# A change to a kernel

A Trainium2 kernel in raw Bass. Each change is traced through the code before it is run; then its result is given, and at the end why.

## The inputs

From the reference program:

~~~python
kernel_name = 'mk_flamingo_gated_d4_seqx_r8_20a6da'
~~~

The reference program's inputs, by name, type and shape:

~~~text
x: float32 [4, 256, 256]
ctx_1024: float32 [4, 256, 128]
fside_BxS2xS2_0: float32 [4, 256, 256]
g_xattn: float32 [4]
g_ffn: float32 [4]
L0_xattn_Wq: float32 [128, 128]
L0_xattn_bq: float32 [128]
L0_xattn_Wk: float32 [128, 128]
L0_xattn_bk: float32 [128]
L0_ffn_gate_W_packed: int32 [2048, 128]
L0_ffn_gate_scales: float32 [2048, 8]
L0_ffn_up_W_packed: int32 [2048, 128]
L0_ffn_up_scales: float32 [2048, 8]
L0_ffn_down_W_packed: int32 [256, 1024]
L0_ffn_down_scales: float32 [256, 64]
L1_ffn_Wr: float32 [16, 256]
L1_ffn_bias: float32 [16]
L1_ffn_Wg: float32 [16, 256, 128]
L1_ffn_Wu: float32 [16, 256, 128]
L1_ffn_Wd: float32 [16, 128, 256]
L1_ffn_sWg: float32 [256, 128]
L1_ffn_sWu: float32 [256, 128]
L1_ffn_sWd: float32 [128, 256]
L2_xattn_Wq: float32 [256, 256]
L2_xattn_bq: float32 [256]
L2_xattn_Wk: float32 [128, 256]
L2_xattn_bk: float32 [256]
L2_xattn_Wv: float32 [128, 256]
L2_xattn_bv: float32 [256]
L2_xattn_Wkv_dca: float32 [128, 512]
L2_xattn_bkv_dca: float32 [512]
L2_xattn_qn_w: float32 [16]
L2_xattn_qn_b: float32 [16]
L2_xattn_kn_w: float32 [16]
L2_xattn_kn_b: float32 [16]
L2_xattn_kn_dca_w: float32 [16]
L2_xattn_kn_dca_b: float32 [16]
L2_xattn_Wo: float32 [256, 256]
L2_xattn_bo: float32 [256]
L2_ffn_ln_w: float32 [256]
L2_ffn_ln_b: float32 [256]
L2_ffn_W1: float32 [1024, 256]
L2_ffn_b1: float32 [1024]
L2_ffn_W2: float32 [256, 1024]
L2_ffn_b2: float32 [256]
L3_xattn_in_proj_w: float32 [256, 128]
L3_xattn_conv_w: float32 [256, 1, 4]
L3_xattn_conv_b: float32 [256]
L3_xattn_x_proj_w: float32 [40, 256]
L3_xattn_dt_proj_w: float32 [256, 8]
L3_xattn_dt_proj_b: float32 [256]
L3_xattn_A_log: float32 [256, 16]
L3_xattn_D: float32 [256]
L3_ffn_gate_w: float32 [8, 256]
L3_ffn_gate_proj: float32 [8, 176, 256]
L3_ffn_up_proj: float32 [8, 176, 256]
L3_ffn_down_proj: float32 [8, 256, 176]
~~~

## The kernel

This version passes the check below. Parts that the changes do not touch are left out, as marked.

~~~python
from contextlib import ExitStack
import concourse.bass as bass
from concourse import mybir
P = 128
B, S, D, C = 4, 256, 256, 128
T = B * S
NT = T // P
KD = D // P
HALF = T // 2
TPH = HALF // P
LN_EPS = 1e-5
ROUND = 12582912.0
# ... lines 13 to 23 left out
class Steps:
    def __init__(self, eng, sem):
        self.eng, self.sem, self.n = eng, sem, 0
    def mark(self, ins):
        ins.then_inc(self.sem, 1)
        self.n += 1
    def settle(self):
        self.eng.wait_ge(self.sem, self.n)
# ... lines 32 to 34 left out
def build(nc, a, out):
    with ExitStack() as ctx:
        def sb(name, shape, dt=F32):
            return ctx.enter_context(nc.sbuf_tensor(name, shape, dt))
        s_out = ctx.enter_context(nc.semaphore("out_stored"))
        held = []
        def sem(name):
            held.append(nc.alloc_semaphore(name=name))
            return held[-1]
# ... lines 44 to 49 left out
        ps = ctx.enter_context(nc.psum_tensor("ps", [P, 8, 512], F32))
# ... lines 51 to 54 left out
        ctxT = sb("ctxT", [P, T])
        yssm = sb("yssm", [P, KD, T])
        ident = sb("ident", [P, P])
        identb = sb("identb", [P, P], BF16)
        iota = sb("iota", [P, P])
        pcol = sb("pcol", [P, 1])
        cnt1 = sb("cnt1", [P, P])
        tri, ones = sb("tri", [P, P], BF16), sb("ones", [P, P], BF16)
        tg = sb("tg", [P, 8])
# ... lines 64 to 69 stand in the diff
        g8 = sb("g8", [P, 8])
        rt3, rt7 = sb("rt3", [P, KD, 16]), sb("rt7", [P, KD, 8])
        h_rows = nc.dram_tensor("h_rows", (T, D), F32).ap()
        y_rows = nc.dram_tensor("y_rows", (31 * P, D), F32).ap()
        bias3 = sb("bias3", [P, 16])
        WORDS_B = WORDS_C = 13056
        low = ExitStack()
        regB = low.enter_context(nc.sbuf_tensor("regB", [P, WORDS_B], F32))
        high = ExitStack()
        regC = high.enter_context(nc.sbuf_tensor("regC", [P, WORDS_C], F32, side="right"))
        class Arena:
            def __init__(self, *regs):
                self.regs = [[r, 0, r.shape[1]] for r in regs]
            def take(self, shape, dt=F32):
                n = 1
                for s in shape:
                    n *= s
                words = n if dt in (F32, I32, U32) else (n + 1) // 2
                words = (words + 7) // 8 * 8
                for r in self.regs:
                    if r[1] + words <= r[2]:
                        v = r[0][:, r[1]:r[1] + (n if dt in (F32, I32, U32) else n // 2)]
                        r[1] += words
                        break
                else:
                    raise ValueError(f"arena full for {shape}: {[(q[1], q[2]) for q in self.regs]}")
                if dt != F32:
                    v = v.bitcast(dt)
                if len(shape) > 1:
                    names = "abcde"[:len(shape)]
                    v = v.rearrange(f"p ({' '.join(names)}) -> p {' '.join(names)}",
                                    **{k: s for k, s in zip(names[1:], shape[1:])})
                return v
# ... lines 103 to 127 left out
        def turn_on_tensor(pe, src, bank0, s_src, src_at, s_turned, dst_psum=None, idn=None, after=None):
# ... lines 129 to 139 left out
        def turned(bank, pt=None):
# ... lines 141 to 146 left out
        def load_packed(sp, s_pk):
            for i, nm in enumerate(("gate", "up", "down")):
                sp.dma_start(raw[i], a[f"L0_{nm}_pk"]).then_inc(s_pk[i], 16)
                for g in range(8):
                    sp.dma_start(scl[i][16 * g:16 * g + 16, :],
                                 a[f"L0_{nm}_sc"][g, :].partition_broadcast(16)).then_inc(s_pk[i], 16)
# ... lines 153 to 171 left out
        def stage0():
# ... lines 173 to 179 left out
            s_c, s_x, s_in = sem("s0_context"), sem("s0_x"), sem("s0_constants")
            s_var, s_sd, s_h = sem("s0_var"), sem("s0_sd"), sem("s0_h")
            s_proj, s_qk, s_en, s_mx = sem("s0_proj"), sem("s0_qk"), sem("s0_en"), sem("s0_mx")
            s_exp, s_att, s_hTp, s_hT = sem("s0_exp"), sem("s0_att"), sem("s0_hTp"), sem("s0_hT")
            s_pk = [sem(f"s0_pk{i}") for i in range(3)]
            s_aTp, s_aT, s_mix, s_v = sem("s0_aTp"), sem("s0_aT"), sem("s0_mix"), sem("s0_v")
            s_tg = sem("s0_gates")
            with nc.Block("stage0") as block:
                @block.sync
                def _(sp):
# ... lines 190 to 194 left out
                    sp.dma_start(g8[:, 0:4], a["g_xattn"].partition_broadcast(P)).then_inc(s_in, 16)
                    sp.dma_start(g8[:, 4:8], a["g_ffn"].partition_broadcast(P)).then_inc(s_in, 16)
                    load_packed(sp, s_pk)
                @block.scalar
                def _(act):
# ... lines 200 to 212 left out
                    for i in range(NT // 2):
                        act.wait_ge(s_hTp, i + 1)
                        nc.scalar.copy(hT[:, :, i * 2 * P:(i + 1) * 2 * P], turned(i)).then_inc(s_hT, 1)
# ... lines 216 to 243 left out
                def _(dve):
# ... lines 245 to 265 left out
                    for b in range(B):
# ... lines 267 to 269 left out
                                                       tg[:, 0:1], xb, ALU.mult, ALU.add)
                    dequant_on_vector(dve, v, dq, s_pk, range(2, 6))
        NST, DTR, TAPS = 16, 8, 4
        NBC = 2 * NST
        arS = Arena(regC)
# ... lines 275 to 280 stand in the diff
             0.0118477560374, -0.0067441046525, 0.00401169096238, -0.00325434358357, 0.00198669635839)
        LDEG = len(L) - 1
        def stage1():
            ar = Arena(regC[:, arS.regs[0][1]:])
            gel = ar.take([2, HALF])
            itm = ar.take([2, HALF])
            HB = B // 2
            RD = 6
            arB, arP = Arena(regB, ar.regs[0][0][:, ar.regs[0][1]:]), Arena(regB)
            dA = arB.take([RD, KD, HB, S])
            dBu, hs = arB.take([KD, HALF]), arB.take([KD, HALF])
            hc = arB.take([2, KD, HALF])
            LP = S + TAPS - 1
            xpad = arP.take([KD, B, LP])
            sA, sB = arP.take([T]), arP.take([T])
            zpos = arP.take([KD, T])
            bcf = arP.take([T])
            in_w = arB.take([KD * P])
            xp_w = arB.take([KD, 3 * NBC + DTR])
            dt_w = arB.take([D])
# ... lines 301 to 306 stand in the diff
                sem("s1_" + n) for n in ("brow", "crow", "bu", "dA", "ready", "scan", "hc", "y"))
# ... lines 308 to 314 stand in the diff
            unit_of = [SCAN0 + g * (LAST - SCAN0) // NGR for g in range(NGR)]
            def groups_at(u):
                return [g for g in range(NGR) if unit_of[g] == u]
            def half(v, k, hf):
                return v[:, k, hf * HALF:(hf + 1) * HALF]
            pair = ps[:, 6:8, :].rearrange("p b n -> p (b n)")
            with nc.Block("stage1") as block:
                @block.sync
                def _(sp):
# ... lines 324 to 329 stand in the diff
                        hf, n = divmod(g, NST)
                        if g == 0:
                            act.wait_ge(s_ready, 1)
                        if g >= RD:
                            act.wait_ge(s_scan, g - RD + 1)
                        for k in range(KD):
                            src = half(dt, k, hf).rearrange("p (b l) -> p b l", b=HB)[:, :, 1:S]
                            nc.scalar.activation(dA[:, g % RD, k, :, 1:S], src, ACT.Exp,
                                                 scale=alog[:, k, n:n + 1]).then_inc(s_dA, 1)
                    def step_exponent(k):
                        act.wait_ge(s_pre, k + 1)
                        w = (sA, sB)[k]
                        nc.scalar.activation(w, pair, ACT.Abs, bias=cw[:, k, TAPS + 1:TAPS + 2]).then_inc(s_e, 1)
                        act.wait_ge(s_e, k + 1)
                        nc.scalar.activation(dt[:, k, :], w, ACT.Exp, scale=-1.0).then_inc(s_dt, 1)
                    norm_on_scalar(act, s_var, s_sd)
                    for k in range(KD):
                        act.wait_ge(s_xi, k + 1)
                        nc.scalar.copy(xpad[:, k, :, TAPS - 1:LP], pair.rearrange("p (b l) -> p b l", b=B)).then_inc(s_xc, 1)
                    for i in range(NT // 2):
                        act.wait_ge(s_hTp, i + 1)
                        nc.scalar.copy(hT[:, :, i * 2 * P:(i + 1) * 2 * P], turned(2 + i)).then_inc(s_hT, 1)
# ... lines 352 to 355 left out
                    for u in range(0, NU, 2):
                        for w in (u, u + 1):
                            act.wait_ge(s_gu, w + 1)
                            if w >= 2:
                                act.wait_ge(s_itm, w - 1)
                            nc.scalar.activation(gel[:, w % 2, :], ps[:, 2 + 2 * (w % 2), :],
# ... lines 362 to 367 stand in the diff
                            due = [g for g in range(NGR) if unit_of[g] <= u + 3]
                            for g in due[issued:]:
                                decays(g)
                            issued = len(due)
                @block.tensor
                def _(pe):
                    def row(g, j):
                        hf, n = divmod(g, NST)
# ... lines 376 to 383 left out
                    def project_context(k):
                        if k >= 1:
                            pe.wait_ge(s_xc, k)
                        for hf in range(2):
                            m = nc.tensor.matmul(ps[:, 6 + hf, :], in_w[:, k * P:(k + 1) * P],
                                                 ctxT[:, hf * HALF:(hf + 1) * HALF], start=True, stop=True)
                        m.then_inc(s_xi, 1)
                    def project_bc():
                        pe.wait_ge(s_z, KD)
                        for hf in range(2):
                            for k in range(KD):
                                m = nc.tensor.matmul(ps[0:3 * NBC + DTR, 6 + hf, :], xp_w[:, k, :],
                                                     half(u_ssm, k, hf), start=k == 0, stop=k == KD - 1)
# ... lines 397 to 402 stand in the diff
                        for hf in range(2):
                            m = nc.tensor.matmul(ps[:, 6 + hf, :], dt_w[dtr, k * P:(k + 1) * P],
                                                 dtl[dtr, hf * HALF:(hf + 1) * HALF], start=True, stop=True)
                        m.then_inc(s_pre, 1)
                    pe.wait_ge(s_w, 96)
# ... lines 408 to 452 left out
                def _(dve):
# ... lines 454 to 467 left out
                    def split_rows_1():
                        dve.wait_ge(s_xp, 1)
# ... lines 470 to 473 left out
                    def split_rows_2():
# ... lines 475 to 479 left out
                        dve.sem_inc(s_bcs, 1)
                    def softplus(k, part):
# ... lines 482 to 489 left out
                            v.link(nc.vector.tensor_tensor(w, w, q, ALU.mult))
                        for c in {0: (8, ), 1: (7, 6, 5, 4), 2: (3, 2, 1)}[part]:
                            v.link(nc.vector.scalar_tensor_tensor(w, w, L[c], q, ALU.add, ALU.mult))
                        if part == 2:
                            v.link(nc.vector.scalar_tensor_tensor(w, w, L[0], t, ALU.add, ALU.mult))
# ... lines 495 to 500 stand in the diff
                    convolve(0)
                    convolve(1)
                    def add_half(hf):
                        dve.wait_ge(s_down, NHC * (hf + 1))
# ... lines 505 to 509 left out
                    def scan_group(g):
# ... lines 511 to 515 left out
                        dve.sem_inc(s_bu, 1)
# ... lines 517 to 521 left out
                        dve.sem_inc(s_scan, 1)
# ... lines 523 to 535 left out
                    for u in range(NU):
# ... lines 537 to 546 left out
                        elif u < SCAN0:
                            softplus(*divmod(u - SP, 3))
                            if u == SCAN0 - 1:
                                v.link(nc.vector.memset(dA[:, :, :, :, 0:1].rearrange("p a b c d -> p (a b c) d"), 0.0))
                                dve.sem_inc(s_ready, 1)
# ... lines 552 to 562 left out
                def _(pool):
                    for g in range(NGR):
# ... lines 565 to 571 left out
                        nc.gpsimd.dma_start(y, hc[:, g % 2], accum_op=ALU.add).then_inc(s_y, 16)
                    pool.wait_ge(s_y, 16 * NGR)
        QEPS, QMAX = 1e-6, 127.0
        def stage2():
# ... lines 576 to 594 left out
            (s_var, s_sd, s_h, s_hTp, s_hT, s_fs, s_v, s_am, s_s, s_xs, s_xsP, s_q, s_qP, s_qT, s_mm, s_rowP, s_row,
             s_gus, s_sil, s_am2, s_s2, s_as, s_asP, s_q2, s_q2P, s_q2T, s_mm2, s_row2P, s_row2, s_tokx, s_tokw, s_rec, s_sc) = (
                sem("s2_" + n) for n in ("var sd h hTp hT fs v am s xs xsP q qP qT mm rowP row gus sil am2 s2 as asP q2 "
# ... lines 598 to 604 left out
            with nc.Block("stage2") as block:
# ... lines 606 to 610 left out
                def _(act):
                    norm_on_scalar(act, s_var, s_sd)
                    for i in range(4):
                        act.wait_ge(s_hTp, i + 1)
                        nc.scalar.copy(hT[:, :, i * 2 * P:(i + 1) * 2 * P], turned(i)).then_inc(s_hT, 1)
                    act.wait_ge(s_am, 1)
                    nc.scalar.activation(am[:, 3, :], am[:, 2, :], ACT.Sqrt).then_inc(s_s, 1)
                    def scale_rows(r, src, tk, q):
                        act.wait_ge(s_rec, r + 1)
                        for t in range(NT // 2, NT):
                            nc.scalar.activation(q[:, t, :], src[:, t, :], ACT.Copy,
                                                 scale=tk[:, 2, t:t + 1]).then_inc(s_sc, 1)
                    for j in range(2):
                        scale_rows(j, feature_rows(j), tok[:, j], q1[:, j])
                    for j, dst in enumerate((xqT, wqT)):
                        for i in range(4):
                            act.wait_ge(s_qP, 4 * j + i + 1)
                            nc.scalar.copy(dst[:, :, i * 2 * P:(i + 1) * 2 * P], turned(4 * j + i, psb)).then_inc(s_qT, 1)
                        if j == 0:
                            act.wait_ge(s_rowP, 1)
                            nc.scalar.copy(rows[:, 0, :], ps[:, 0:2, :].rearrange("p b n -> p (b n)")).then_inc(s_row, 1)
# ... lines 632 to 637 left out
                    for j, dst in enumerate((aqT, dqT)):
                        act.wait_ge(s_q2P, j + 1)
                        nc.scalar.copy(dst, psb[:, 4 + j, 0:T]).then_inc(s_q2T, 1)
                        if j == 0:
                            act.wait_ge(s_row2P, 1)
                            nc.scalar.copy(rows[:, 1, :], ps[:, 6:8, :].rearrange("p b n -> p (b n)")).then_inc(s_row2, 1)
                @block.tensor
                def _(pe):
                    turn_on_tensor(pe, h, 0, s_h, lambda t: t + 1, s_hTp)
                    def turn_back(src, bank0, sem_src, at):
                        pe.wait_ge(sem_src, at)
# ... lines 649 to 703 left out
                def _(dve):
                    v = Steps(dve, s_v)
                    norm_on_vector(dve, v, s_var, s_sd, s_h)
                    def channel_scales(m, s_ready, s_root):
                        v.link(nc.vector.tensor_scalar(m[:, 0:2, :], m[:, 0:2, :], QEPS, None, ALU.max))
                        v.link(nc.vector.reciprocal(m[:, 1, :], m[:, 1, :]))
                        nc.vector.tensor_tensor(m[:, 2, :], m[:, 0, :], m[:, 1, :], ALU.mult).then_inc(s_ready, 1)
# ... lines 711 to 713 left out
                    def row_scales(tk, amax_src, s_ready=None):
# ... lines 715 to 717 left out
                        if s_ready is not None:
                            nc.vector.tensor_copy(tk[:, 0, :], tk[:, 1, :]).then_inc(s_ready, 1)
# ... lines 720 to 754 left out
                    dve.sem_inc(s_gus, 1)
# ... lines 756 to 761 left out
                    nc.vector.tensor_tensor(tiles(wd2, S), tiles(ctxT[:, :], S),
                                            am2[:, 2, :].unsqueeze(2).broadcast_to([P, B, S]), ALU.mult).then_inc(s_as, 1)
# ... lines 764 to 780 left out
        def stage6():
            ar = Arena(regC)
            sil, gated = ar.take([NT, D]), ar.take([NT, D])
            s_var, s_sd, s_h, s_sil, s_gt, s_gP, s_v = (sem("s6_" + n) for n in ("var sd h sil gt gP v").split())
# ... lines 785 to 825 left out
        def load_w3(sp):
# ... lines 827 to 833 left out
            sp.dma_start(bias3[:, :], a["L1_bias"].partition_broadcast(P)).then_inc(s_w3, 16)
# ... lines 835 to 851 left out
        def mx_limit(dst, tmp, am, s_done):
            nc.vector.tensor_tensor(dst, tmp, mx_wide(am, 2, tmp.shape[1]), ALU.min).then_inc(s_done, 1)
# ... lines 854 to 860 left out
        QW = 2 * FF * KD // NQ5
# ... lines 862 to 864 left out
        def quantize_w5(dve, v, u, raw5, wq5, tmp5, am5, s_wq):
            piece, step = divmod(u - 2, 2)
            if not 0 <= piece < NQ5:
                return
            part = lambda w: blocks(w.rearrange("p j n -> p (j n)")[:, piece * QW:(piece + 1) * QW])
# ... lines 870 to 894 left out
        def moe_stage(tag, E, NC, W, router, gate_col, s_weights, loads, ar, parts, sel_name,
# ... lines 896 to 905 left out
            if with_w5:
                raw5, wq5, tmp5, am5 = ar.take([2, KD * FF]), ar.take([2, KD * FF], BF16), ar.take([QW]), ar.take([3, QW // BLK])
                s_wq, s_wqT = sem(f"{tag}_wq"), sem(f"{tag}_wqT")
            (s_var, s_sd, s_h, s_hTp, s_hT, s_v, s_lg, s_ein, s_exp, s_comb, s_cTp, s_cT, s_gu, s_gel, s_itm, s_down,
             s_add, s_tw, s_hL, s_wH, s_wL, s_sl, s_sel, s_zero) = (sem(f"{tag}_" + n) for n in (
# ... lines 911 to 916 left out
            with nc.Block(tag) as block:
# ... lines 918 to 929 left out
                def _(act):
                    def high_part(u):
# ... lines 932 to 935 left out
                        nc.scalar.copy(wP[HI][:, u % RING, :], W[:, u % NC, :]).then_inc(s_wH, 1)
# ... lines 937 to 939 left out
                    for i in range(NT // 2):
                        act.wait_ge(s_hTp, i + 1)
                        nc.scalar.copy(hT[:, :, i * 2 * P:(i + 1) * 2 * P], turned(2 + i)).then_inc(s_hT, 1)
                    act.wait_ge(s_ein, 1)
                    if shared:
                        nc.scalar.activation(ex, lg, ACT.Exp).then_inc(s_exp, 1)
                    else:
                        nc.scalar.activation(col[:, 1, :], col[:, 0, :], ACT.Exp).then_inc(s_exp, 1)
# ... lines 948 to 955 left out
                    nc.scalar.copy(cS[0:KC, :], ps[0:KC, 6:8, :].rearrange("p b n -> p (b n)")).then_inc(s_cT, 1)
# ... lines 957 to 1109 left out
        def sparse_moe(tag, E, F, NB, W, WE, router, gate_col, s_weights, loads, ar, shared=False, bias=None,
# ... lines 1111 to 1115 left out
            NG, NY = 4, 4
# ... lines 1117 to 1142 left out
            if with_w5:
                raw5, wq5, tmp5, am5 = ar.take([2, KD * FF]), ar.take([2, KD * FF], BF16), ar.take([QW]), ar.take([3, QW // BLK])
                s_wq, s_wqT = sem(f"{tag}_wq"), sem(f"{tag}_wqT")
            NS = NT if shared else 0
            (s_var, s_sd, s_h, s_hTp, s_hT, s_v, s_lg, s_ein, s_exp, s_hrow, s_unit, s_both, s_rank, s_tokr, s_ohr, s_inv, s_eb, s_rid,
             s_xTp, s_xT, s_gu, s_sil, s_itm, s_iTp, s_iT, s_y, s_yo, s_x) = (sem(f"{tag}_" + n) for n in (
                 "var sd h hTp hT v lg ein exp hrow unit both rank tokr ohr inv eb rid "
                 "xTp xT gu sil itm iTp iT y yo x").split())
            s_got = [sem(f"{tag}_got{i}") for i in range(NG)]
            s_st = [sem(f"{tag}_stored{i}") for i in range(NY)]
            s_yk = [sem(f"{tag}_yk{i}") for i in range(NT)]
            over = lambda v: v.unsqueeze(2).broadcast_to([P, NT, E])
            xrows = out.rearrange("b (h p) d -> p (b h) d", p=P)
            with nc.Block(tag) as block:
# ... lines 1157 to 1174 left out
                def _(pool):
                    pool.wait_ge(s_hrow, 32)
                    pool.wait_ge(s_rid, 1)
                    for b in range(NB):
                        if b >= NG:
                            pool.wait_ge(s_xTp, b - NG + 1)
                        nc.gpsimd.indirect_dma_start(xg[:, b % NG, :], None, h_rows,
                                                     bass.IndirectOffsetOnAxis(rowid[:, b:b + 1], 0)).then_inc(s_got[b % NG], 16)
# ... lines 1183 to 1192 left out
                def _(act):
                    norm_on_scalar(act, s_var, s_sd)
                    for i in range(NT // 2):
                        act.wait_ge(s_hTp, i + 1)
                        nc.scalar.copy(hT[:, :, i * 2 * P:(i + 1) * 2 * P], turned(2 + i)).then_inc(s_hT, 1)
                    act.wait_ge(s_ein, 1)
                    if shared:
                        nc.scalar.activation(ex, lg, ACT.Exp).then_inc(s_exp, 1)
                    else:
                        nc.scalar.activation(col[:, 1, :], col[:, 0, :], ACT.Exp).then_inc(s_exp, 1)
# ... lines 1203 to 1223 left out
                def _(pe):
# ... lines 1225 to 1249 left out
                    def turn_rows(u):
                        pe.wait_ge(s_got[u % NG], 16 * (u // NG + 1))
# ... lines 1252 to 1287 left out
                    at = {}
# ... lines 1289 to 1430 left out
        NH, HD, NDCA = 16, 16, 16
        HPAD = 2 * HD
        SCALE4, EPS4 = HD ** -0.5, 1e-6
        NMAIN = S - NDCA
        VW = 2 * (HD + 1)
        HC, KS, KA = 64, 3 * HD, 3 * HD + 4
        HPB = P // HC
        NBLK = NH // HPB
        def stage4(k4T, q4T, regD):
            ar = Arena(regA, regD, regC)
            qpad, kpad = ar.take([2, 2, NH, HC]), ar.take([2, 2, NH, HC])
# ... lines 1442 to 1467 stand in the diff
            NHB = B * NH
            NSET, NVB = 2 + 8 + 4, 4
            TK, TQ, MAX0, TM = 0, 2, 4, 13
            def flat(v):
                return v.rearrange("p a b -> p (a b)")
            with nc.Block("stage4") as block:
                @block.sync
                def _(sp):
                    sp.dma_start(wkv, a["q4_wkv"]).then_inc(s_wk, 16)
                    sp.dma_start(wdca, a["q4_wdca"]).then_inc(s_wk, 16)
                    sp.dma_start(mask, a["q4_mask"]).then_inc(s_w, 16)
                    sp.dma_start(wq, a["q4_wq"]).then_inc(s_w, 16)
                    row = lambda nm: a[nm].partition_broadcast(P)
                    sp.dma_start(bkv[:, 0, :], row("q4_bkv")).then_inc(s_w, 16)
                    sp.dma_start(bkv[0:NMAIN - P, 1, :], a["q4_bkv"].partition_broadcast(NMAIN - P)).then_inc(s_w, 16)
                    sp.dma_start(bkv[NMAIN - P:P, 1, :], a["q4_bdca"].partition_broadcast(NDCA)).then_inc(s_w, 16)
                    sp.dma_start(bq, row("q4_bq")).then_inc(s_w, 16)
                    sp.dma_start(bo, row("q4_bo")).then_inc(s_w, 16)
                    sp.dma_start(qn, row("q4_qn")).then_inc(s_w, 16)
                    sp.dma_start(kn[:, 0], row("q4_kn")).then_inc(s_w, 16)
# ... lines 1488 to 1493 stand in the diff
                    nc.gpsimd.tensor_copy(ctxm[:, :, 0:NMAIN - P], c[:, :, 0:NMAIN - P]).then_inc(s_ctx, 1)
                    nc.gpsimd.memset(ctxm[:, :, NMAIN - P:P], 0.0).then_inc(s_ctx, 1)
                    nc.gpsimd.memset(ctxd[:, :, 0:NMAIN - P], 0.0).then_inc(s_ctx, 1)
                    nc.gpsimd.tensor_copy(ctxd[:, :, NMAIN - P:P], c[:, :, NMAIN - P:P]).then_inc(s_ctx, 1)
                    for v_ in (qpad, kpad):
# ... lines 1499 to 1511 left out
                    def add_biases(b):
                        for t in (2 * b, 2 * b + 1):
                            pool.wait_ge(s_kve, t + 1)
                            nc.gpsimd.tensor_tensor(kv[:, t, :], kv[:, t, :], bkv[:, t % 2, :], ALU.add).then_inc(s_kb, 1)
                        pool.wait_ge(s_qe, b + 1)
                        nc.gpsimd.tensor_tensor(q[:, 2 * b:2 * b + 2, :], q[:, 2 * b:2 * b + 2, :],
                                                bq.unsqueeze(1).broadcast_to([P, 2, D]), ALU.add).then_inc(s_kb, 1)
                    def place_values(b):
                        pool.wait_ge(s_kb, 3 * (b + 1))
                        for t in (2 * b, 2 * b + 1):
                            for j in range(2):
                                mk = mask[:, t % 2, j:j + 1]
                                src = kv[:, t, :].rearrange("p (g d) -> p g d", d=HPAD)[:, :, HD:HPAD]
                                c0 = j * (HD + 1)
                                nc.gpsimd.tensor_scalar(vaug[:, t, :, c0:c0 + HD], src, mk, None,
                                                        ALU.mult).then_inc(s_va, 1)
                    add_biases(0)
                    add_biases(1)
                    place_values(0)
                    add_biases(2)
# ... lines 1532 to 1537 stand in the diff
                    def keep_kv(t):
                        act.wait_ge(s_kv, t + 1)
                        nc.scalar.copy(kv[:, t, :], ps[:, t % 4, :]).then_inc(s_kve, 1)
                    def keep_q(b):
                        act.wait_ge(s_q, b + 1)
                        nc.scalar.copy(flat(q[:, 2 * b:2 * b + 2, :]), ps[:, 4 + b, :]).then_inc(s_qe, 1)
                    def squares(b):
                        act.wait_ge(s_sqi, 2 * b + 2)
                        for i, src in enumerate((kview, groups(q))):
                            nc.scalar.activation(sq[:, i, :].rearrange("p (g d) -> p g d", d=HD),
                                                 src[:, NG * b:NG * (b + 1), :], ACT.Square).then_inc(s_sq, 1)
                    def roots(b):
                        act.wait_ge(s_qv, b + 1)
                        nc.scalar.activation(dev[:, b], st[:, 0], ACT.Sqrt).then_inc(s_qs, 1)
                    keep_kv(0)
                    keep_kv(1)
                    for i in range(NT // 2):
                        act.wait_ge(s_hTp, i + 1)
                        nc.scalar.copy(hT[:, :, i * 2 * P:(i + 1) * 2 * P], turned(4 + i)).then_inc(s_hT, 1)
# ... lines 1557 to 1565 left out
                    def evacuate(b, i, hf):
                        act.wait_ge(s_T, 3 * b + i + 1)
                        if i == 0 and b >= 2:
                            act.wait_ge(s_pv, NH // 2 * (b - 1))
                        dst = (k4T, q4T, q4T)[i]
                        blks = slice(hf * NBLK // 2, (hf + 1) * NBLK // 2)
                        nc.scalar.copy(flat(dst[:, b % 2, blks]), flat(ps[:, 2 * hf:2 * hf + 2, :])).then_inc(s_Te, 1)
                    def exponent(n):
                        act.wait_ge(s_s2, n + 1)
                        if n >= 4:
                            act.wait_ge(s_pv, n // 2 - 1)
                        nc.scalar.activation(prob[:, n % 4, :], ps[:, 4 + n % 2, :], ACT.Exp, scale=SCALE4).then_inc(s_p, 1)
                    def evacuate_values(j):
                        act.wait_ge(s_pv, j + 1)
# ... lines 1580 to 1590 stand in the diff
                                if b + 1 < B and slot in (first, first + 1):
                                    evacuate(b + 1, i, slot - first)
                            if b == -1 and slot in (1, 14, 15):
                                squares(1 + max(0, slot - 13))
                                roots(1 + max(0, slot - 13))
                        if b == -1:
                            exponent(0)
                    for i in range(4):
                        act.wait_ge(s_oP, i + 1)
                        nc.scalar.copy(hT[:, :, i * 2 * P:(i + 1) * 2 * P], turned(i)).then_inc(s_oT, 1)
# ... lines 1601 to 1721 left out
                def _(dve):
# ... lines 1723 to 1728 left out
                    def center_heads(b):
                        dve.wait_ge(s_kb, 3 * (b + 1))
# ... lines 1731 to 1736 left out
                        for i, src in both(b):
                            nc.vector.tensor_tensor(src, src, wide(st[:, 2, i, :]), ALU.subtract).then_inc(s_sqi, 1)
                    def variances(b):
# ... lines 1740 to 1742 left out
                        if b >= 1:
                            dve.wait_ge(s_qs, b)
                        nc.vector.tensor_scalar(st[:, 0], st[:, 1], 1.0 / HD, EPS4, ALU.mult, ALU.add).then_inc(s_qv, 1)
                    def scale_heads(b):
                        dve.wait_ge(s_qs, b + 1)
# ... lines 1748 to 1761 left out
                    def pads(b, which):
                        for src, pad, lo, his, s_done in (
                                (kview, kpad, HD, (0, 2 * HD), s_kp), (groups(q), qpad, 2 * HD, (0, HD), s_qp))[which:which + 1]:
                            dst = pad[:, b % 2].rearrange("p t g d -> p (t g) d").bitcast(F32R)
# ... lines 1766 to 1771 left out
                    def maxima(b, g):
# ... lines 1773 to 1775 left out
                        dst = nm[:, b % 2, t, h0:h0 + 4, :].rearrange("p (c j) d -> p j c d", j=2)
# ... lines 1777 to 1779 left out
                    def place_maxima(b):
                        dve.wait_ge(s_mx, 16 * (b + 1))
                        dst = qpad[:, b % 2].rearrange("p t g d -> p (t g) d").bitcast(F32R)
                        src = nm[:, b % 2].rearrange("p t g d -> p (t g) d")
                        v.link(nc.vector.tensor_copy(dst[:, :, KS:KS + 2], src))
                        nc.vector.tensor_tensor(dst[:, :, KS + 2:KS + 4], src, dst[:, :, KS:KS + 2].bitcast(F32),
                                                ALU.subtract).then_inc(s_qm, 1)
                    def normalize(j):
                        b, pair = divmod(j, NH // 2)
                        dve.wait_ge(s_pt, j + 1)
                        pv = ps[:, 6 + j % 2, 0:4 * VW].rearrange("p (c d) -> p c d", d=HD + 1)
                        v.link(nc.vector.reciprocal(rz, pv[:, :, HD]))
                        v.link(nc.vector.tensor_tensor(part, pv[:, :, 0:HD], rz.unsqueeze(2).broadcast_to([P, 8, HD]),
                                                       ALU.mult))
# ... lines 1794 to 1799 stand in the diff
                    affine_heads(0)
                    pads(0, 0)
                    pads(0, 1)
                    for b in range(-1, B):
                        for slot in range(NH):
                            n = b * NH + slot
                            if n >= 2 and n % 2 == 0:
                                normalize(n // 2 - 1)
                            if b + 1 < B and MAX0 <= slot < MAX0 + 8:
# ... lines 1809 to 1814 stand in the diff
                            step = slot - (12 if b >= 0 else 2)
                            if b + 2 < B and step == 0:
                                scale_heads(b + 2)
                            if b + 2 < B and step == 1:
                                affine_heads(b + 2)
                            if b + 2 < B and step == 2 and b >= 0:
                                dve.wait_ge(s_T, 3 * (b + 1))
                            if b + 2 < B and step in ((2, 3) if b >= 0 else (1,)):
                                for which in ((step - 2,) if b >= 0 else (0, 1)):
# ... lines 1824 to 1831 left out
        def stage5():
# ... lines 1833 to 1845 left out
            (s_var, s_sd, s_h, s_var2, s_sd2, s_h2, s_b, s_v, s_hw, s_hb, s_ra, s_rs, s_q1, s_q1P, s_q1T, s_y1, s_y1b,
             s_g1, s_q2, s_q2P, s_q2T, s_y2, s_x) = (
                sem("s5_" + n) for n in ("var sd h var2 sd2 h2 b v hw hb ra rs q1 q1P q1T y1 y1b g1 q2 q2P q2T y2 x").split())
            with nc.Block("stage5") as block:
                @block.sync
                def _(sp):
                    for dst, nm in ((lnw, "L2_lnw"), (lnb, "L2_lnb"), (b1, "L2_b1"), (b2, "L2_b2")):
                        sp.dma_start(dst, a[nm].partition_broadcast(P)).then_inc(s_b, 16)
# ... lines 1854 to 1873 left out
                def _(act):
# ... lines 1875 to 1877 left out
                    for i in range(4):
                        act.wait_ge(s_q1P, i + 1)
                        nc.scalar.copy(q1T[:, :, i * 2 * P:(i + 1) * 2 * P], turned(4 + i, psb)).then_inc(s_q1T, 1)
# ... lines 1881 to 1972 left out
        def float32r_parts(tag, sel_columns):
            held_parts = ExitStack()
            def part(name, shape):
# ... lines 1976 to 1985 left out
        with (nc.sbuf_tensor("k4T", [P, 2, NBLK, S], F32R) as k4T,
              nc.sbuf_tensor("q4T", [P, 2, NBLK, S], F32R) as q4T,
              nc.sbuf_tensor("regD", [P, WORDS_B - 4 * NBLK * S], F32) as regD):
            stage4(k4T, q4T, regD)
        regB = low.enter_context(nc.sbuf_tensor("regB2", [P, WORDS_B], F32))
# ... lines 1991 to 2067 left out
~~~

## The check

Each version is built for the chip and then run in the instruction-level simulator with its race detector on. The run must end, and the outputs must be finite and agree with the reference within bounds. A version can fail by a data race, a semaphore race, a deadlock, NaN or inf, wrong values, a read of memory that it has not written, or a refusal by the build. The simulator fills memory that was never written with NaN and refuses most reads of bytes that still belong to an earlier tile. The race detector takes semaphore waits and drains, with what follows from them, as order. Queue order serves between TensorE's matmuls and transposes, except in the row-tile case below; on another engine it does not order a compute instruction's write after an earlier compute instruction's read, whatever the distance. It also counts as data races, when nothing orders them, two engines on one PSUM bank and 32-partition quadrant, reads included; two matmuls from different row tiles of one tiling mode into one bank and quadrant; and two Pool instructions in which different Q7 cores both read or both write the same 16 partitions, the cores being counted from each operand's start partition. A wait on an engine's compute instruction covers its earlier compute instructions. Most reads of SBUF or PSUM bytes last written under another tensor's name are refused, padding included.

## Change 1, to the kernel above

~~~diff
--- before.py
+++ after.py
@@ -64,6 +64,8 @@
         lnst = sb("lnst", [P, NT, 6])
         lnmv = sb("lnmv", [P, NT, 2])
         lnsd = sb("lnsd", [P, 2, NT])
+        dt_late, du_late = sb("dt_late", [P, KD, HALF]), sb("du_late", [P, KD, HALF])
+        alog_late = sb("alog_late", [P, KD, 16])
         W1q = sb("W1q", [P, KD, 4 * D], BF16)
         W2q = sb("W2q", [P, 4 * D // P, D], BF16)
         regA = sb("regA", [P, 12288])
@@ -275,6 +277,10 @@
         u_ssm, dt, du = arS.take([KD, T]), arS.take([KD, T]), arS.take([KD, T])
         cw = arS.take([KD, TAPS + 3])
         alog = arS.take([KD, NST])
+        bc_rows = nc.dram_tensor("bc_rows", (NBC, T), F32).ap()
+        LATE_AT = [[(0, 1, 2), (3, 5, 7), (9, 13, 15)]] * 3 + [[(3 * i, 3 * i + 1, 3 * i + 2) for i in range(5)]]
+        LATE = [tuple(16 * b + i for i in at) for b, heads in enumerate(LATE_AT) for at in heads]
+        NLATE = len(LATE)
         bcs = arS.take([T], BF16)
         selb = arS.take([NBC], BF16)
         L = (0.810930216216, -0.288527111915, 0.132609761683, -0.0676876229793, 0.0366112232653, -0.0205713852149,
@@ -301,6 +307,8 @@
             dtl = arB.take([T])
             bc1, bc2 = arB.take([T], BF16), arB.take([T], BF16)
             self_ = arB.take([NBC])
+            bc32 = arB.take([T])
+            s_bc32, s_bcd, s_late, s_softp = sem("s1_bc32"), sem("s1_bc_stored"), sem("s1_late"), sem("s1_softplus")
             s_var, s_sd, s_h, s_hTp, s_hT = (sem("s1_" + n) for n in ("var", "sd", "h", "hTp", "hT"))
             s_gu, s_gel, s_itm, s_down, s_add, s_v = (sem("s1_" + n) for n in ("gu", "gel", "itm", "down", "add", "v"))
             s_b, s_c, s_bu, s_dA, s_ready, s_scan, s_hc, s_y = (
@@ -308,7 +316,7 @@
             s_w, s_xi, s_xc, s_u, s_z, s_xp, s_bcs, s_pre, s_e, s_dt, s_max, s_A, s_skip = (
                 sem("m_" + n) for n in "w xi xc u z xp bcs pre e dt max A skip".split())
             NU = 2 * NHC
-            NGR = 2 * NST
+            NGR = 2 * NST - NLATE
             SP = 3
             SCAN0 = SP + 3 * KD
             LAST = NU - 2
@@ -324,6 +332,9 @@
                     for dst, nm in ((in_w, "m_in"), (cw, "m_cw"), (alog, "m_alog"), (xp_w, "m_xp"),
                                     (dt_w[3 * NBC:3 * NBC + DTR, :], "m_dtw"), (self_[0:3 * NBC, :], "m_sel")):
                         sp.dma_start(dst, a[nm]).then_inc(s_w, 16)
+                    sp.wait_ge(s_bc32, 1)
+                    sp.dma_start(bc_rows, bc32[0:NBC, :]).then_inc(s_bcd, 16)
+                    sp.wait_ge(s_bcd, 16)
                 @block.scalar
                 def _(act):
                     def decays(g):
@@ -362,6 +373,14 @@
                                                  ACT.Gelu_apprx_tanh).then_inc(s_gel, 1)
                         if u == 0:
                             nc.scalar.activation(alog, alog, ACT.Exp).then_inc(s_A, 1)
+                            act.wait_ge(s_xp, 1)
+                            nc.scalar.copy(bc32[0:NBC, :], pair[0:NBC, :]).then_inc(s_bc32, 1)
+                        if u == SCAN0 + 1:
+                            act.wait_ge(s_softp, KD)
+                            for dst, src in ((dt_late, dt), (du_late, du)):
+                                nc.scalar.copy(dst[:, :, :], src[:, :, HALF:T]).then_inc(s_late, 1)
+                            act.wait_ge(s_ready, 1)
+                            nc.scalar.copy(alog_late[:, :, :], alog).then_inc(s_late, 1)
                         if u in (2, 4):
                             step_exponent(u // 2 - 1)
                         if u >= SCAN0 - 2:
@@ -397,6 +416,7 @@
                         m.then_inc(s_xp, 1)
                     def project_steps(k):
                         pe.wait_ge(s_bcs, 1)
+                        pe.wait_ge(s_bc32, 1)
                         if k >= 1:
                             pe.wait_ge(s_max, k)
                         dtr = slice(3 * NBC, 3 * NBC + DTR)
@@ -495,6 +515,7 @@
                             dve.wait_ge(s_max, k + 1)
                             v.link(nc.vector.tensor_tensor(t, w, zpos[:, k, :], ALU.add))
                             v.link(nc.vector.tensor_tensor(q, t, u_ssm[:, k, :], ALU.mult))
+                            dve.sem_inc(s_softp, 1)
                     v.mark(nc.vector.memset(xpad[:, :, :, 0:TAPS - 1], 0.0))
                     dve.wait_ge(s_w, 96)
                     v.link(nc.vector.tensor_copy(selb[0:3 * NBC, :], self_[0:3 * NBC, :]))
@@ -1442,26 +1463,34 @@
             kv = ar.take([NT, 2 * D])
             q = ar.take([NT, D])
             NG = 2 * NH
-            sq = ar.take([2, NG * HD])
+            late = ar.take([7 * T])
+            dAl = late[:, 0:2 * T].rearrange("p (r k b l) -> p r k b l", r=2, k=KD, b=2)
+            rows_l = late[:, 2 * T:4 * T].rearrange("p (r j n) -> p r j n", r=2, j=2)
+            dBl = late[:, 4 * T:5 * T].rearrange("p (k n) -> p k n", k=KD)
+            hcl = late[:, 5 * T:7 * T].rearrange("p (r k n) -> p r k n", r=2, k=KD)
+            early = Arena(late)
+            sq = early.take([2, NG * HD])
             vaug = ar.take([NT, NH, VW])
             prob = ar.take([4, 2 * S])
-            wq, wkv, wdca, wo = ar.take([KD, D]), ar.take([2 * D]), ar.take([2 * D]), ar.take([KD, D])
-            ctxm, ctxd = ar.take([B, P]), ar.take([B, P])
-            bkv = ar.take([2, 2 * D])
-            bq, bo = ar.take([D]), ar.take([D])
+            wq, wkv, wdca, wo = early.take([KD, D]), early.take([2 * D]), early.take([2 * D]), ar.take([KD, D])
+            ctxm, ctxd = early.take([B, P]), early.take([B, P])
+            bkv = early.take([2, 2 * D])
+            bq, bo = early.take([D]), ar.take([D])
             qn, kn = ar.take([2, HD]), ar.take([2, 2, HD])
             mask = ar.take([2, 2])
-            st = ar.take([3, 2, NG])
+            st = early.take([3, 2, NG])
             dev = ar.take([B, 2, NG])
             rz = ar.take([8])
             pvT = ar.take([2, 2 * S])
             nm = ar.take([2, 2, NH, 2])
             o = h
-            part = ar.take([8, HD])
+            part = cnt1[:, :].rearrange("p (c d) -> p c d", d=HD)
             (s_var, s_sd, s_h, s_hTp, s_hT, s_wk, s_w, s_v, s_q, s_qe, s_kv, s_kve, s_kb, s_qv, s_qs, s_sqi, s_sq, s_kp, s_qp, s_T, s_Te,
              s_s1, s_mx, s_qm, s_s2, s_p, s_pv, s_pe, s_pt, s_o, s_oP, s_oT, s_fin, s_ctx, s_va) = (
                 sem("s4_" + n) for n in ("var sd h hTp hT wk w v q qe kv kve kb qv qs sqi sq kp qp T Te s1 mx qm s2 p pv pe pt o oP oT "
                                          "fin ctx va").split())
+            s_lrow = [sem(f"s4_late_rows{i}") for i in range(2)]
+            s_ldA, s_lbu, s_lscan, s_lhc, s_ly, s_lzero = (sem("s4_late_" + n) for n in "dA bu scan hc y zero".split())
             groups = lambda w: w.rearrange("p t (g d) -> p (t g) d", d=HD)
             kview = kv.rearrange("p t (g d) -> p (t g) d", d=HPAD)[:, :, 0:HD]
             wide = lambda c: c.unsqueeze(2).broadcast_to([P, NG, HD])
@@ -1488,6 +1517,15 @@
                     sp.dma_start(kn[0:NMAIN - P, 1], a["q4_kn"].partition_broadcast(NMAIN - P)).then_inc(s_w, 16)
                     sp.dma_start(kn[NMAIN - P:P, 1], a["q4_kd"].partition_broadcast(NDCA)).then_inc(s_w, 16)
                     sp.dma_start(wo, a["q4_wo"]).then_inc(s_w, 16)
+                    sp.wait_ge(s_qs, B)
+                    sp.wait_ge(s_kb, 3 * B)
+                    for g in range(NLATE):
+                        n = NST - NLATE + g
+                        if g >= 2:
+                            sp.wait_ge(s_lhc, g - 1)
+                        for j in range(2):
+                            sp.dma_start(rows_l[:, g % 2, j, :], bc_rows[j * NST + n, HALF:T].partition_broadcast(P)
+                                         ).then_inc(s_lrow[g % 2], 16)
                 @block.gpsimd
                 def _(pool):
                     c = ctxT[:, :].rearrange("p (b two n) -> p b two n", two=2, n=P)[:, :, 1, :]
@@ -1532,6 +1570,14 @@
                     add_biases(3)
                     for b in range(1, B):
                         place_values(b)
+                    pool.wait_ge(s_qs, B)
+                    nc.gpsimd.memset(dAl[:, :, :, :, 0:1].rearrange("p r k b l -> p (r k b) l"), 0.0).then_inc(s_lzero, 1)
+                    for g in range(NLATE):
+                        pool.wait_ge(s_lhc, g + 1)
+                        if g >= 1:
+                            pool.wait_ge(s_ly, 16 * g)
+                        nc.gpsimd.dma_start(yssm[:, :, HALF:T], hcl[:, g % 2], accum_op=ALU.add).then_inc(s_ly, 16)
+                    pool.wait_ge(s_ly, 16 * NLATE)
                 @block.scalar
                 def _(act):
                     norm_on_scalar(act, s_var, s_sd)
@@ -1580,11 +1626,25 @@
                         if j >= 2:
                             act.wait_ge(s_pt, j - 1)
                         nc.scalar.copy(pvT[0:VW, j % 2, :], ps[0:VW, 6 + j % 2, :]).then_inc(s_pe, 1)
+                    def late_decays(g):
+                        n = NST - NLATE + g
+                        if g == 0:
+                            act.wait_ge(s_qs, B)
+                            act.wait_ge(s_kb, 3 * B)
+                        if g >= 2:
+                            act.wait_ge(s_lscan, g - 1)
+                        for k in range(KD):
+                            src = dt_late[:, k, :].rearrange("p (b l) -> p b l", b=2)[:, :, 1:S]
+                            nc.scalar.activation(dAl[:, g % 2, k, :, 1:S], src, ACT.Exp,
+                                                 scale=alog_late[:, k, n:n + 1]).then_inc(s_ldA, 1)
+                    decays_at = {max(0, at[0] - 4): g for g, at in enumerate(LATE)}
                     for b in range(-1, B):
                         for slot in range(NH):
                             n = b * NH + slot + 1
                             if 0 <= n < NHB and b >= 0:
                                 exponent(n)
+                            if b >= 0 and b * NH + slot in decays_at:
+                                late_decays(decays_at[b * NH + slot])
                             if n >= 2 and n % 2 == 0:
                                 evacuate_values(n // 2 - 1)
                             for i, first in enumerate((TK, TQ, TM)):
@@ -1794,6 +1854,27 @@
                         both = part.rearrange("p (h t c) d -> p h t c d", h=2, t=2)
                         dst = o[:, 2 * b:2 * b + 2, :].rearrange("p t (g d) -> p g t d", d=HD)[:, 2 * pair:2 * pair + 2]
                         nc.vector.tensor_tensor(dst, both[:, :, :, 0, :], both[:, :, :, 1, :], ALU.add).then_inc(s_o, 1)
+                    def late_step(g, step):
+                        wide = lambda j: rows_l[:, g % 2, j, :].unsqueeze(1).broadcast_to([P, KD, HALF])
+                        if step == 0:
+                            dve.wait_ge(s_lrow[g % 2], 32 * (g // 2 + 1))
+                            if g >= 1:
+                                dve.wait_ge(s_lscan, g)
+                            nc.vector.tensor_tensor(dBl, du_late[:, :, :], wide(0), ALU.mult).then_inc(s_lbu, 1)
+                        elif step == 1:
+                            dve.wait_ge(s_ldA, KD * (g + 1))
+                            dve.wait_ge(s_lzero, 1)
+                            dve.wait_ge(s_lbu, g + 1)
+                            if g >= 2:
+                                dve.wait_ge(s_ly, 16 * (g - 1))
+                            nc.vector.tensor_tensor_scan(hcl[:, g % 2].rearrange("p k n -> p (k n)"),
+                                                         dAl[:, g % 2].rearrange("p k b l -> p (k b l)"),
+                                                         dBl.rearrange("p k n -> p (k n)"), 0.0, ALU.mult,
+                                                         ALU.add).then_inc(s_lscan, 1)
+                        else:
+                            dve.wait_ge(s_lscan, g + 1)
+                            nc.vector.tensor_tensor(hcl[:, g % 2], hcl[:, g % 2], wide(1), ALU.mult).then_inc(s_lhc, 1)
+                    late_at = {head: (g, step) for g, at in enumerate(LATE) for step, head in enumerate(at)}
                     center_heads(0)
                     variances(0)
                     scale_heads(0)
@@ -1809,6 +1890,8 @@
                                 maxima(b + 1, slot - MAX0)
                                 if slot == MAX0 + 7:
                                     place_maxima(b + 1)
+                            if n in late_at:
+                                late_step(*late_at[n])
                             if b == -1 and slot in (0, 1, 12, 13, 14, 15):
                                 c = 1 + max(0, slot - 10) // 2
                                 (center_heads, variances)[slot % 2](c)
~~~

### Trace

**Step 1. Inventory.**
- Buffers: `dt_late`, `du_late` [128,2,512] and `alog_late` [128,2,16], 8320 bytes per partition.
- Constants: DRAM `bc_rows` (32,1024). `LATE` has 3·3+5 = 14 triples, so `NGR` goes from 32 to 18.
- Stage 1 takes: `bc32` (1024 words) and semaphores `s_bc32`, `s_bcd`, `s_late`, `s_softp`.
- Stage 1 sync: stores `bc32[0:32]` to DRAM.
- Stage 1 scalar: copies `pair[0:32]` (PSUM banks 6 and 7, quadrant 0) at u=0, and copies dt, du, alog at u=10.
- Stage 1 tensor: `project_steps` also waits `s_bc32`. Stage 1 vector: increments `s_softp`.
- Stage 4 arena: `late` overlays early buffers, and `part` moves to `cnt1`.
- Stage 4 sync, Pool, scalar and vector: row loads, accumulating DMAs, decays and late scans.

**Step 2. Space.** In stage 1, regC already holds 6144+16+32+512+16 = 6720 words, then gel and itm bring it to 8768, leaving 4288. In `arB`, 6144+1024+1024+2048+256+208+256+1024+512+512+32 = 13040 of 13056, so `bc32` falls into the regC tail and fits. In stage 4, regA takes qpad, kpad and kv (12288 exactly). regD takes q, prob, wo, bo (2048+2048+512+256 = 4864 exactly). regC takes late 7168, vaug 4352, qn 32, kn 64, mask 8, dev 256, rz 8, pvT 1024, nm 128 = 13040 of 13056. The arenas fit. The global SBUF total cannot be formed, since lines 51 to 54 are left out.

**Step 3. Group arithmetic.** Stage 1 does g=0..17: g=16,17 are half 1, n=0,1. Stage 4 uses `n = NST - NLATE + g` = 2..15, also half 1. Together they cover all 16 states once. The row index `j * NST + n` reaches 31 of 32.

**Step 4. The copy out of `pair`.** The scalar lines are `act.wait_ge(s_xp, 1)` and `nc.scalar.copy(bc32[0:NBC, :], pair[0:NBC, :])`. `s_xp` comes from the matmuls of `project_bc` into `ps[0:104, 6 + hf, :]`. The RAW is ordered, and the destination is legal for ScalarE. Who else touches banks 6 and 7 at this point?

PE: `project_steps` overwrites them, but now has `pe.wait_ge(s_bc32, 1)` beside `pe.wait_ge(s_bcs, 1)`. That WAR is closed.

VectorE: `split_rows_1` begins with `dve.wait_ge(s_xp, 1)`, the same event. It is what turns the projected rows into the bf16 pieces, and it sits ahead of `split_rows_2` and `dve.sem_inc(s_bcs, 1)`. Its body (lines 470 to 473) is left out, but its wait on the projection and the release of the banks through `s_bcs` show it as a reader of `pair`, rows in quadrant 0 included. No other printed consumer evacuates these rows.

Is the ACT read ordered against the DVE read? ACT waits neither `s_bcs` nor any other DVE increment here. At u=0 its waits are `s_gu` ≥ 1 and ≥ 2, both from PE, and the `s_itm` wait needs w ≥ 2. In the other direction, no DVE line waits on `s_bc32`. An indirect order would need DVE to wait for an ACT instruction after the copy, such as `s_gel` ≥ 3. The increments `s_gel` 1 and 2 and `s_A` all precede it. The vector loop gives softplus u=3 onward (`SP = 3`), so the two split parts belong to u=0..2. Part 1 at u=0 or u=1 would need at most gel 2. Only a part 1 placed at u=2 behind gel 3 would be ordered; lines 537 to 546 are left out.

The Trainium skill's PSUM page says that any two engines on the same bank and quadrant collide, ScalarE-read with VectorE-read included. The detector counts that as a data race. The new `s_bc32` protects only the PE overwrite. This place stays open.

**Step 5. Can ACT's new wait at u=0 hang?** ACT has already served gelu 0 and 1. `project_bc` needs `s_z`, which comes from convolutions fed by earlier ACT copies. `step_exponent(0)` comes at u=2, after the copy. No printed cycle appears.

**Step 6. Late copies at u=10.** `SCAN0 + 1` = 10 is even, so the loop over even u reaches it. `s_softp` reaches 2 at the two part-2 softplus calls, u=5 and u=8, each behind `v.link`. `s_ready` comes at DVE u=8. ACT waits for both. The alog exponent is followed by the ordinary decays; whether the hidden DVE code finishes alog before `s_ready` is the passing order that `decays` depends on too. Sound.

**Step 7. DRAM rows.** Sync waits `s_bc32`, stores and waits 16. Stage 4 reads after the block's end. Ordered.

**Step 8. Overlay in stage 4.** Early offsets: sq 0, wq 1024, wkv 1536, wdca 2048, ctxm 2560, ctxd 3072, bkv 3584, bq 4608, st 4864..5056. `rows_l` at 2048..4096 is loaded after `s_qs` ≥ 4 and `s_kb` ≥ 12, which follow all bias adds and, through `s_kve` and `s_qe`, all projections. `dBl` at 4096..5120 covers st, bq and the second half of bkv. The DVE write waits `s_lrow`, whose DMA waited for both counts, so it follows the last Sqrt and the last bias add. `dAl` covers sq, wq, wkv and is gated by the same two waits on ACT; the Pool memset waits `s_qs` and its own `s_kb` chain precedes it through `place_values`. These hold.

**Step 9. Late loops.** g=0: rows 32, `s_ldA` 2, zero 1, lbu 1, scan 1, hc 1, DMA. g=2: rows need 64 on slot 0 after `s_lhc` ≥ 1, decays need `s_lscan` ≥ 1, hcl slot 0 needs `s_ly` ≥ 16. g=13: rows 32·7 = 224, `s_ldA` 28, `s_ly` ≥ 192; Pool waits 208 and then 224. Two row DMAs share one semaphore, but each wait takes the full 32 of both, and the next pair comes only after `s_lhc`. Accumulating DMAs are serialised by `s_ly`. No hang.

**Step 10. `part` in `cnt1`.** 8·16 = 128 words fit. Whether a later stage still reads `cnt1` as a constant lies in left-out lines, so it remains a secondary risk.

**Step 11. Weighing.** The deciding place is Step 4: ACT and DVE both start reading banks 6 and 7, quadrant 0, from `s_xp` ≥ 1, with no printed wait between them. It is met in stage 1, before the stage 4 risk. The forecast is a data race on PSUM; the residual doubt is the hidden position of `split_rows_1`.

Verdict before the run: it fails with a data race (chance of passing: 27 in 100).

### Result

The version failed with a data race.

~~~text
PsumBankConflict: PSUM bank conflict (core 0): Activation READ(ps) and the earlier DVE READ(ps) both use PSUM bank 6, partitions 0-31, and nothing orders them: the earlier instruction is DVE instruction #123 and engine Activation is only synchronized with DVE instructions through #119.
Prior Instruction I-1065 : DVE TensorTensor wait:S[s1_v]>=27 out=[dt.float32@regB_set+6168:[[13056, 96], [1, 1024]]] in=[dt.float32@ps_set+3072:[[4096, 96], [1, 1024]], dt.bfloat16@regB_set+23968:[[26112, 96], [1, 1024]]] op=AluOpType.subtract  update:S[s1_v]++1
Current Instruction I-415 : ACT TensorCopy wait:S[m_xp]>=1 out=[dt.float32@regC_set+8768:[[13056, 32], [1, 1024]]] in=[dt.float32@ps_set+3072:[[4096, 32], [1, 1024]]]  update:S[s1_bc32]++1
~~~

## Trying a fix

Step 4 found it: Activation I-415 and DVE I-1065 (#123) read bank 6, partitions 0-31, with synchronization only through #119. Moving the copy to DVE before `s_bcs` removes it without a new wait. Separately, `decays_at` gives groups 0 and 1 key 0, losing group 0; distinct keys are needed.

~~~diff
--- before.py
+++ after.py
@@ -374,6 +374,4 @@
                         if u == 0:
                             nc.scalar.activation(alog, alog, ACT.Exp).then_inc(s_A, 1)
-                            act.wait_ge(s_xp, 1)
-                            nc.scalar.copy(bc32[0:NBC, :], pair[0:NBC, :]).then_inc(s_bc32, 1)
                         if u == SCAN0 + 1:
                             act.wait_ge(s_softp, KD)
@@ -498,4 +496,5 @@
                         v.mark(nc.vector.tensor_copy(bcs[2 * NBC:R, :], bcf[2 * NBC:R, :]))
                         v.settle()
+                        nc.vector.tensor_copy(bc32[0:NBC, :], pair[0:NBC, :]).then_inc(s_bc32, 1)
                         dve.sem_inc(s_bcs, 1)
                     def softplus(k, part):
@@ -1638,5 +1637,5 @@
                             nc.scalar.activation(dAl[:, g % 2, k, :, 1:S], src, ACT.Exp,
                                                  scale=alog_late[:, k, n:n + 1]).then_inc(s_ldA, 1)
-                    decays_at = {max(0, at[0] - 4): g for g, at in enumerate(LATE)}
+                    decays_at = {max(g, at[0] - 4): g for g, at in enumerate(LATE)}
                     for b in range(-1, B):
                         for slot in range(NH):
~~~

The PSUM readers of the projected rows are then on one engine, and `project_steps` still waits for `s_bc32` before overwriting them. Decay keys become 0, 1, 5, 12 and onward, all distinct, so `s_ldA` reaches the required 28 and group 0 keeps its gates. No storage is added. The remaining risks are later use of `cnt1`, hidden consumers of `yssm`, and the global SBUF total, on which left-out lines decide. Chance of passing: 77 in 100.

The patched version passed the check.

The run confirms both edits together, in the simulator only; it was not run on a chip. Neither hunk was tested alone. The patch cures both faults: the copy is on one engine with the DVE reads, and the keys are distinct. That all readers of the projected rows are then on one engine is a guess at left-out lines.

## Why change 1 failed

The check's rule counts two engines on one PSUM bank and quadrant, reads included. The Trainium skill's PSUM page says the same of the chip: overlapping ScalarE and VectorE reads raise `PSUM_COLLISION` and mostly return wrong data. A chip run would be harmed whenever the two overlap. Before the change, the printed lines had no ACT read of these rows.

For the second fault, a Python dict keeps only the last value given to a key.

The trace in hindsight. The forecast was right. Step 4 decided it; it rested on the left-out body of `split_rows_1` and on hidden loop lines, which the message backs.

Step 9 is false: "g=13: ... `s_ldA` 28" and "No hang". Of 14 groups, g=0 and g=1 share key 0, so 13 run and `s_ldA` can reach only 2·13 = 26, while the last scan waits for 28. Its "g=0: ... `s_ldA` 2" is met by g=1's increments, with `dAl` slot 0 lacking its decays. No run showed this hang. Step 8's claim that `dAl` "is gated by the same two waits on ACT" is false for the same reason: those waits stand under `if g == 0:` in `late_decays`, which is never called with 0 there. The patched version uses `max(g, at[0] - 4)`, whose 14 keys differ, so both waits are issued.

Step 10's doubt about `cnt1` and step 6's about alog are settled for the simulator by the pass, as is step 2's open SBUF total for the build.

To carry over. When a change adds a second engine's read of a PSUM bank and 32-partition quadrant, order it against the other engine's reads of that bank and quadrant as well as the producer and the next overwrite, or put the reads on one engine. When a change builds a dict of issue points with a clamp such as `max(0, ...)`, count the distinct keys against the increments awaited.
